# A change to a kernel

A Trainium2 kernel in raw Bass. Each change is traced through the code before it is run; then its result is given, and at the end why.

## The inputs

From the reference program:

~~~python
kernel_name = 'mk_adaln_ffn_d1_seqx_r4_70ee34'
~~~

The reference program's inputs, by name, type and shape:

~~~text
x: float32 [64, 64, 512]
itok_B_0_7: int32 [64]
fside_8xS_0: float32 [8, 64]
L0_cond_weights: float32 [8, 64, 64]
L0_ffn_gate_weight: float32 [16, 512]
L0_ffn_expert_bias: float32 [16]
L0_ffn_gate_proj: float32 [16, 256, 512]
L0_ffn_up_proj: float32 [16, 256, 512]
L0_ffn_down_proj: float32 [16, 512, 256]
L0_ffn_shared_gate: float32 [256, 512]
L0_ffn_shared_up: float32 [256, 512]
L0_ffn_shared_down: float32 [512, 256]
~~~

## The kernel

This version passes the check below. Parts that the changes do not touch are left out, as marked.

~~~python
from contextlib import ExitStack
import concourse.bass as bass
from concourse import mybir
F32 = mybir.dt.float32
F32R = mybir.dt.float32r
F16 = mybir.dt.float16
I32 = mybir.dt.int32
U32 = mybir.dt.uint32
ALU = mybir.AluOpType
ACT = mybir.ActivationFunctionType
AX = mybir.AxisListType
P = 128
B, C, H = 64, 64, 512
N = B * C
NT = N // P
E, TOPK = 16, 4
NG, GS, TOPG = 4, 4, 2
SCALING = 2.5
I = 256
HK, IK = H // P, I // P
UP = HK * 2 * I
EW = UP + IK * H
BC = 8
NB = NT // BC
BE = BC * E
SPLITS = 3
NS = 8
# ... lines 28 to 34 stand in the diff
QUADS = 4
Q = P // QUADS
DUO_TILES = 2
SPREADS = QUADS + 1
WRING = 2 * RING
SP_PACK = 4
SP_BITS = 6
PAD_SETS = 4
PADS = PAD_SETS * P
PIECES = 3
PW = EW // PIECES
LAST_PIECE = (2 * SPLITS - 1) * PIECES - 1
# ... lines 47 to 50 left out
X_CHUNK = 4
# ... lines 52 to 54 left out
               10: ("words",), 11: ("columns",), 12: ("tables",), 14: ("read_words",), 15: ("read_sp_words",),
               22: ("fill_idx",)}
ENTRY_STEPS = {9: (0,), 11: (1,), 13: (2, 3), 14: (4,), 15: (5,), 16: (6, 7), 17: (8, 9), 18: (10, 11), 19: (12, 13),
               20: (14, 15)}
N_GROUPS = NT // ENTRIES
# ... lines 60 to 77 stand in the diff
FIRST_GATHER = 20
GATHERS = {20: (0, 1), 21: (2, 3), 22: (4, 5), 23: (6, 7), 25: (8, 9), 26: (10, 11), 27: (12, 13)}
class Tile:
    def __init__(self, rnd, slot):
        self.rnd, self.slot = rnd, slot
    def __add__(self, d):
        return Tile(self.rnd + (self.slot + d) // RING, (self.slot + d) % RING)
    def done(self, d=0):
        return self.rnd * RING + (self.slot + d)
def tile_at(n):
    return Tile(n // RING, n % RING)
def run_tiles(eng, first, head, rounds, tail, step):
    for n in range(first, first + head):
        step(tile_at(n), n, n - first)
    start = first + head
# ... lines 93 to 97 left out
    for n in range(start, start + tail):
        step(tile_at(n), n, n - start)
def build(nc, x, itok, fside, cond_w, gate_w, expert_bias, ffn_w, out):
    x_rows = x.rearrange("b c t -> (b c) t")
    h_rows = nc.dram_tensor("h_rows", [N + PADS, H + E], F32).ap()
    with ExitStack() as ctx:
        def sb(name, shape, dt=F32):
            return ctx.enter_context(nc.sbuf_tensor(name, shape, dt))
# ... lines 106 to 109 left out
        ident = sb("ident", [P, P])
        before = sb("before", [P, P])
        ones = sb("ones", [P, P])
        key16 = sb("key16", [P, E])
        group_c = sb("group_c", [P, BC, NG])
        iota_tile = sb("iota_tile", [P, NRP])
        lane_q = sb("lane_q", [P, P, DUO], F16)
        tile_q = sb("tile_q", [P, NRP, DUO], F16)
        token_no = sb("token_no", [P, NT])
# ... lines 119 to 125 stand in the diff
        fside2 = sb("fside2", [NS, 2 * C])
        bias_tok = sb("bias_tok", [P, NT])
        gate_sb = sb("gate_sb", [P, HK * E])
        ebias = sb("ebias", [P, E])
        raw_w = sb("raw_w", [P, 2 * EW])
        with nc.sbuf_tensor("kept_w", [P, SPLITS * 2 * EW], F32) as kept_w:
            pass
        split_w = sb("split_w", [P, SPLITS * 2 * EW], F32R)
        cond_sb = sb("cond_sb", [P, NS * C])
        x_ring = sb("x_ring", [P, RING, H])
        cw_ring = sb("cw_ring", [P, RING, P])
        tok_ring = sb("tok_ring", [P, RING, H + E])
        w_ring = sb("w_ring", [P, WRING, E])
        aT = sb("aT", [P, 2, H])
        xT_hi = sb("xT_hi", [P, 2, H], F32R)
        xT_lo = sb("xT_lo", [P, 2, H], F32R)
# ... lines 142 to 144 left out
        y_ring = sb("y_ring", [P, YRING, H])
        x_duo = x_ring[:].rearrange("p (d w) h -> p d (w h)", w=DUO_TILES).rearrange(
            "p d (j w e) -> p d j w e", j=QUADS, w=DUO_TILES)
        zeros = y_ring[:].rearrange("p r h -> p (r h)")[:, 0:H + E]
        scores = sb("scores", [P, NT * E])
        def home(flat, size):
            at = [0]
# ... lines 152 to 165 left out
        in_cw = home(cw_ring[:].rearrange("p s c -> p (s c)"), RING * P)
        in_x = home(x_ring[:].rearrange("p s h -> p (s h)"), RING * H)
# ... lines 168 to 190 left out
        tiles_e = sb("tiles_e", [P, E])
        pairs1 = in_cw([P, E, E])
        pairs2 = in_cw([P, E, E])
        e_tmp = in_cw([P, 13, E])
# ... lines 195 to 218 stand in the diff
        sp_rows = sb("sp_rows", [1, NRP])
        sp_pairs = sb("sp_pairs", [1, NRP // 2])
        sp_word = sb("sp_word", [1, NRP // SP_PACK], I32)
        slot_e = cond_sb
# ... lines 223 to 226 left out
        entry = sb("entry", [P, ENTRY_RING, PAIRS // DUO, NRP, DUO], F16)
        table = sb("table", [P, NR])
        table_up = sb("table_up", [P, NR])
        table_pad = sb("table_pad", [P, NR])
        idx_all = sb("idx_all", [P, NR], U32)
        psT = [ps(f"psT{i}") for i in range(2)]
        psGU = [ps(f"psGU{i}") for i in range(2)]
        psY = [ps(f"psY{i}") for i in range(2)]
# ... lines 235 to 240 left out
        itok_loaded = sem("itok_loaded")
# ... lines 242 to 268 left out
        tables_ready = sem("tables_ready")
        words_summed = sem("words_summed")
        order_ready = sem("order_ready")
        words_ready = sem("words_ready")
        sp_words_summed = sem("sp_words_summed")
# ... lines 274 to 279 left out
        scattered = [sem(f"scattered{s}") for s in range(YRING)]
# ... lines 281 to 292 left out
        down_done = sem("down_done")
        y_ready = sem("y_ready")
        SMALL = 2 * 16
        TURNS = (NR - RING) // (2 * RING) * 2
        FFN = (0, NT + NR - RING * TURNS - 1, TURNS, 1)
        EARLY = (0, NT + 2 * RING, TURNS - 2, NR - RING * TURNS)
        LAST = NT + NR - 1
        def split_slot(raw_piece, split_piece):
            at = split_piece * PW
            return (raw_w[:, bass.ds(raw_piece * PW, PW)], split_w[:, bass.ds(at, PW)],
                    split_w[:, bass.ds(at + EW, PW)])
        def first_piece(turn, j):
            return split_slot(turn % 2 * PIECES + j, turn * 2 * PIECES + j)
        def y_round(t):
            return t.rnd * (RING // YRING) + t.slot // YRING
        def rows(t, ap):
            return ap[bass.ds(t.done() * P, P), 0:H]
        def shared_tile(n):
            return (n - KEPT_IN_X) % NT
        def kept_xT(tile):
            if tile >= NT - KEPT_IN_X:
                return x_ring[:, tile % RING, :]
            at = (1 + tile // KEPT) * 2 * EW + KEPT_ORDER[tile % KEPT] * H
            return kept_w[:, at:at + H]
        def is_shared(n):
            return n is not None and n < NT
# ... lines 319 to 325 stand in the diff
            sp.dma_start(gate_sb[:], gate_w).then_inc(small_loaded, 16)
            sp.dma_start(ebias[:], expert_bias.partition_broadcast(P)).then_inc(small_loaded, 16)
            def load_x(n):
                t = tile_at(n)
                sp.wait_ge(cond_done, t.done(1 - RING))
                sp.dma_start(x_ring[:, t.slot, :], rows(t, x_rows)).then_inc(x_in[t.slot], 16)
            for n in range(NT):
                t = tile_at(n)
                if n + RING < NT:
                    load_x(n + RING)
                if n == SHARED_LOAD:
                    sp.dma_start(raw_w[:, 0:EW], ffn_w[E]).then_inc(shared_loaded, 16)
                sp.wait_ge(h_ready, n + 1)
                sp.dma_start(rows(t, h_rows), tok_ring[:, t.slot, 0:H]).then_inc(h_stored[t.slot], 16)
            def load_raw(turn, odd):
                expert = sp.value_load(order[0:1, bass.ds(turn, 1)], min_val=0, max_val=E - 1)
                sp.dma_start(raw_w[:, bass.ds(odd * EW, EW)],
                             ffn_w[bass.ds(expert, 1), :, :].rearrange("o p w -> (o p) w")
                             ).then_inc(raw_loaded, 16)
            def shuffle(t, n, w_slot, tiles):
                if n is None or n >= NT + RING:
                    sp.wait_ge(turned, t.done(tiles - NT - RING))
                    sp.sem_inc(sp_clear, 1)
                for k in range(tiles):
                    sp.wait_ge(gathered[t.slot + k], (t.rnd - (NT // RING - 1)) * 16)
                    sp.sem_inc(sp_clear, 1)
                duo = t.slot // DUO_TILES
                for quad in range(QUADS):
                    q = quad * Q
                    x_part = x_duo[q:q + Q, duo, :, 0:tiles, :]
                    sp.dma_start(x_part.rearrange("b j w e -> b (j w) e") if tiles == DUO_TILES else x_part[:, :, 0, :],
                                 tok_ring[:, t.slot:t.slot + tiles, quad * P:(quad + 1) * P]
                                 ).then_inc(shuffled[duo], 16)
                sp.dma_start(w_ring[:, w_slot:w_slot + tiles, :], tok_ring[:, t.slot:t.slot + tiles, H:H + E]
                             ).then_inc(shuffled[duo], 16)
            def shared_step(t, n):
                if n in RAW_LOADS:
                    turn = RAW_LOADS[n]
                    if turn == 1:
                        sp.wait_ge(order_ready, 1)
                    else:
                        sp.wait_ge(low_done, PIECES * (turn - 1))
                        sp.wait_ge(raw_loaded, 16 * (turn - 1))
                    load_raw(turn, turn % 2)
            kept = []
            def routed_step(t, n):
                k = t.slot % SP_PACK
                if k == 0:
                    kept[:] = [sp.value_load(sp_word[0:1, bass.ds(
                        t.rnd * (RING // SP_PACK) + (t.slot // SP_PACK - NT // SP_PACK), 1)])]
                word = (kept[0] >> (SP_BITS * k)) & ((1 << SP_BITS) - 1)
                with sp.If(word):
                    turn = (word >> 1).with_bounds(min_val=0, max_val=E)
                    with sp.If(turn):
                        sp.wait_ge(low_done, (turn + 1) * PIECES)
                        sp.sem_inc(sp_clear, 1)
                        sp.wait_ge(raw_loaded, (turn + 1) * 16)
# ... lines 383 to 389 stand in the diff
                    sp.sem_inc(sp_clear, 1)
                sp.wait_ge(y_ready, t.done(1))
                sp.sem_inc(scatter_ok, 1)
            def step(t, n, j):
                if t.slot % DUO_TILES == 0:
                    if n is None:
                        shuffle(t + SHUFFLE_AHEAD, None, (j + SHUFFLE_AHEAD) % WRING, DUO_TILES)
                    else:
                        spread_from = EARLY_AHEAD if n <= NT else SHUFFLE_AHEAD
                        spread_to = EARLY_AHEAD if n < NT else SHUFFLE_AHEAD
                        for m in range(n + spread_from, n + spread_to + 1, DUO_TILES):
                            if NT <= m <= LAST:
                                shuffle(tile_at(m), m, m % WRING, 1 if m == LAST else DUO_TILES)
                if is_shared(n):
                    shared_step(t, n)
                else:
                    if n == NT:
                        sp.wait_ge(sp_words_ready, 1)
                    routed_step(t, n)
            run_tiles(sp, *EARLY, step)
        @block.gpsimd
        def _(pool):
# ... lines 412 to 417 left out
            link(pool.affine_select(out=ident[:], in_=ident[:], compare_op=ALU.not_equal, fill=1.0,
# ... lines 419 to 422 left out
            iota(part_no[:], [[0, 1]], 0, 1)
            pool.sem_inc(consts, 1)
            def late_consts():
                link(pool.affine_select(out=before[:], in_=ones[:], compare_op=ALU.is_gt, fill=0.0,
                                        base=0, pattern=[[1, P]], channel_multiplier=-1))
                iota(key16[:], [[-1, E]], E, 0)
                iota(group_c[:], [[0, BC], [-1, NG]], TOPG, 0)
                iota(iota_tile[:], [[1, NRP]], 0, 0)
                iota(pad_rows[:], [[0, NRP // PAD_SETS], [P, PAD_SETS]], N - N // 2, 1)
                half = NT // 2
                iota(token_no[:, 0:half], [[P, half]], -N // 2, 1)
                iota(token_no[:, half:NT], [[P, half]], 1, 1)
                pool.sem_inc(consts, 1)
                iota(lane_q[:], [[1, P], [0, DUO]], 0, 0)
# ... lines 437 to 450 stand in the diff
                subjects = [pool.value_load(itok_row[0:1, 2 * n + half:2 * n + half + 1]) & (NS - 1)
                            for half in range(2)]
                if n == 0:
                    pool.wait_ge(cond_loaded, 16)
                elif n >= RING:
                    pool.wait_ge(cond_done, n + 1 - RING)
                for half, subject in enumerate(subjects):
# ... lines 458 to 463 left out
                elif n == PAD_STORES:
                    clear_pads()
            def gather(r):
                if r >= RING:
                    pool.wait_ge(shuffled[r % RING // DUO_TILES], 16 * SPREADS * (r // RING))
                pool.indirect_dma_start(tok_ring[:, r % RING, :], None, h_rows[:, :],
# ... lines 470 to 475 stand in the diff
            for n in range(NT):
                s = n % YRING
                pool.wait_ge(y_ready, n + 1)
                pool.wait_ge(x_copied[n // X_CHUNK], 16)
                pool.dma_start(rows(tile_at(shared_tile(n)), out), y_ring[:, s, :], accum_op=ALU.add
                               ).then_inc(scattered[s], 16)
                if n == WEIGHTS_STORE:
                    pool.wait_ge(weights_ready, NB)
                    pool.dma_start(h_rows[0:N, H:H + E].rearrange("(c p) e -> p c e", p=P), weights_te[:]
                                   ).then_inc(weights_stored, 16)
                if n == FIRST_GATHER:
                    pool.wait_ge(weights_stored, 16)
                    pool.wait_ge(slots_ready, 1)
                    for s in range(YRING):
                        pool.wait_ge(scattered[s], 16)
# ... lines 491 to 495 left out
            for s in range(YRING):
                pool.wait_ge(scattered[s], 16 * (NT // YRING + 1))
            for r in range(NR):
                if r + AHEAD < NR:
                    gather(r + AHEAD)
                pool.wait_ge(scatter_ok, r + 1)
                scatter(r)
            for s in range(YRING):
# ... lines 504 to 509 stand in the diff
                act.dma_start(x_ring[:, n, :], rows(tile_at(n), x_rows)).then_inc(x_in[n], 16)
            act.wait_ge(blank, 2)
            act.activation(warm[:], ones[:, 0:1], ACT.Sigmoid)
            def copy_x(k):
                first = shared_tile(k * X_CHUNK)
                chunk = slice(first * P, (first + X_CHUNK) * P)
# ... lines 516 to 520 left out
            def copy_xT(t, n):
                if n is not None and n <= 2:
                    act.wait_ge(a_xT_ready, NT if n == 2 else shared_tile(n) + 1)
                elif not is_shared(n):
                    act.wait_ge(turned, t.done(1 - NT))
                if n is None or n >= 2:
                    act.wait_ge(gu_done, t.done(-1))
                xT = kept_xT(shared_tile(n)) if is_shared(n) else psT[t.slot % 2][:]
                act.activation(xT_hi[:, t.slot % 2, :], xT, ACT.Copy).then_inc(xhi_ready, 1)
            for n in range(NT + 2):
                t = tile_at(n)
                if n < NT:
                    act.wait_ge(cond_done, n + 1)
                    if n >= RING:
                        act.wait_ge(h_stored[t.slot], t.rnd * 16)
# ... lines 536 to 538 left out
                if 1 <= n <= NT:
                    act.wait_ge(a_xposed, n)
                    act.activation(kept_xT(n - 1), psT[(n + 1) % 2][:], ACT.Copy).then_inc(a_xT_ready, 1)
# ... lines 542 to 553 left out
            def copy_hidT(t, n):
                act.wait_ge(hid_xposed, t.done(1))
                if n is None or n >= 2:
                    act.wait_ge(down_done, t.done(-1))
                act.activation(hidT_hi[:, t.slot % 2, :], psH[:, 0:I], ACT.Copy).then_inc(hidhi_ready, 1)
            def copy_y(t, n):
                s = t.slot % YRING
                act.wait_ge(down_done, t.done(1))
                if n == 0:
                    for k in range(1, YRING):
                        act.wait_ge(scattered[k], 16)
                act.wait_ge(scattered[s], (y_round(t) + 1) * 16)
                act.activation(y_ring[:, s, :], psY[t.slot % 2][:], ACT.Copy).then_inc(y_ready, 1)
            def next_weights(t, word):
                turn = (word >> 8) & 31
                raw_piece, split_piece = word & 7, (word >> 3) & 31
                def piece(k):
# ... lines 571 to 573 left out
                with act.If(turn):
# ... lines 575 to 578 left out
                    with act.If(more_pieces):
                        act.wait_ge(down_done, t.done(-1))
# ... lines 581 to 594 left out
            def step(t, n, j):
                if n is None or n >= 3:
                    copy_y(t + -3, None if n is None else n - 3)
                if n is None or 0 < n < LAST:
# ... lines 599 to 601 left out
                if not is_shared(n):
                    word = act.value_load(act_word[0:1, bass.ds(t.done(-NT), 1)])
                act.wait_ge(gu_done, t.done(1))
                if n is None or n >= 2:
                    act.wait_ge(hid_ready, t.done(-1))
                act.activation(silu[:, t.slot % 2, :], psGU[t.slot % 2][:, 0:I], ACT.Silu
# ... lines 608 to 612 left out
                if not is_shared(n):
                    next_weights(t, word)
                elif n in HIGHS:
# ... lines 616 to 618 left out
                    act.wait_ge(xT_ready, KEPT_IN_X + (turn - 1) * KEPT + (j + 1) * (KEPT // PIECES))
                    split_high(turn, j)
                if n in X_COPIES:
                    copy_x(X_COPIES[n])
# ... lines 623 to 629 stand in the diff
            pe.wait_ge(blank, 2)
            for _ in range(WARM_UP):
                pe.matmul(psM[:, 0:P], ones[:], ones[:], start=True, stop=True)
            pe.wait_ge(consts, 1)
            def bias():
                pe.wait_ge(subj_ready, 1)
                subj = subj1h[:, :].rearrange("n (c two) -> n two c", two=2)
                for half in range(2):
                    mm = pe.matmul(psH[:, half * NT:(half + 1) * NT], fside2[:], subj[:, half, :],
                                   start=True, stop=True)
                mm.then_inc(bias_ps, 1)
            def transposes(dst, src, parts):
                for k in range(parts):
                    mm = pe.transpose(dst[:, k * P:(k + 1) * P], src[:, k * P:(k + 1) * P], ident[:])
                return mm
            def positions(b):
# ... lines 646 to 651 left out
                mm = pe.matmul(psM[:, 0:BE], ones[:], cum[:, b * BC:(b + 1) * BC, :].rearrange("p c e -> p (c e)"),
                               start=False, stop=True)
                if b == NB - 1:
                    mm = pe.matmul(psM[:, BE:BE + E], ones[:], cum[:, NT, :], start=True, stop=True)
                mm.then_inc(pos_done, 1)
            for n in range(NT + 2):
                t = tile_at(n)
                if n < NT:
                    pe.wait_ge(x_in[t.slot], (t.rnd + 1) * 16)
# ... lines 661 to 663 left out
                    pe.matmul(psY[n % 2][:], cw_ring[:, t.slot, :], x_ring[:, t.slot, :],
# ... lines 665 to 667 left out
                elif n == 2:
                    pe.wait_ge(small_loaded, SMALL)
                if 1 <= n <= NT:
# ... lines 671 to 673 left out
                    transposes(psT[(n - 1) % 2], tok_ring[:, (n - 1) % RING, 0:H], HK).then_inc(a_xposed, 1)
                if n >= 2:
# ... lines 676 to 679 left out
                    for k in range(HK):
                        mm = pe.matmul(psGU[n % 2][:, 0:E], xT[:, k * P:(k + 1) * P],
                                       gate_sb[:, k * E:(k + 1) * E], start=(k == 0), stop=(k == HK - 1))
                    mm.then_inc(logits_done, 1)
                if n in PE_POS:
# ... lines 685 to 706 stand in the diff
                    pe.wait_ge(hidT_ready, t.done())
                transposes(psH, hid[:, t.slot % 2, :], IK).then_inc(hid_xposed, 1)
            def weights(t, n):
                if is_shared(n):
                    return lambda col: split_w[:, col:col + H], None
                word = pe.value_load(pe_word[0:1, bass.ds(t.done(-NT), 1)])
                at = pe.snap((word >> 6).with_bounds(min_val=0, max_val=SPLITS - 1) * (2 * EW))
                return lambda col: split_w[:, bass.ds(at + col, H)], word & 63
            def split_product(dst, high, low, slot, parts, w, col):
                for k in range(parts):
                    c = slice(k * P, (k + 1) * P)
                    for a, at in ((high, 0), (high, EW), (low, 0)):
                        mm = pe.matmul(dst, a[:, slot, c], w(at + col + k * H), start=(k == 0 and a is high and at == 0),
                                       stop=(k == parts - 1 and a is low))
                return mm
            def gate_up(t, n, w, needed):
                if needed is not None:
                    pe.wait_ge(low_done, needed)
                pe.wait_ge(xT_ready, t.done(1))
                if n is None or n >= 2:
                    pe.wait_ge(hid_ready, t.done(-1))
                split_product(psGU[t.slot % 2][:], xT_hi, xT_lo, t.slot % 2, HK, w, 0).then_inc(gu_done, 1)
            def down(t, n, w):
                pe.wait_ge(hidT_ready, t.done(1))
                if n is None or n >= 2:
                    pe.wait_ge(y_ready, t.done(-1))
                split_product(psY[t.slot % 2][:], hidT_hi, hidT_lo, t.slot % 2, IK, w, UP).then_inc(down_done, 1)
            def fill_slots(g):
# ... lines 735 to 738 left out
                for q in range(PAIRS):
                    d, half = q // DUO, q % DUO
                    mm = pe.matmul(psM[:, 0:NRP], lane1h[:, s, d, :, half], entry[:, s, d, :, half],
                                   start=(g == 0 and q == 0), stop=(g == N_GROUPS - 1 and q == PAIRS - 1),
                                   skip_group_check=True)
                mm.then_inc(table_done, 1)
# ... lines 745 to 748 left out
            def step(t, n, j):
# ... lines 750 to 753 left out
                elif n == 1:
                    pe.wait_ge(scored, NT)
                at, needed = weights(t, n)
                kept.append(at)
                gate_up(t, n, kept[-1], needed)
                if n != 0:
                    xpose_hid(t + -1, None if n is None else n - 1)
                if n in PE_POS_FFN:
# ... lines 762 to 769 stand in the diff
                if n is None or n >= 2:
                    down(t + -2, None if n is None else n - 2,
                         kept[-3] if j >= 2 else weights(t + -2, None if n is None else n - 2)[0])
            run_tiles(pe, *FFN, step)
            xpose_hid(tile_at(LAST), LAST)
            for n in (LAST - 1, LAST):
                down(tile_at(n), n, weights(tile_at(n), n)[0])
        @block.vector
        def _(v):
            count = [0]
            def put(ins):
                count[0] += 1
                ins.then_inc(dve, 1)
            def settle():
                v.wait_ge(dve, count[0])
            def link(ins):
                put(ins)
                settle()
            def tt(o, a, b, op):
                put(v.tensor_tensor(o, a, b, op))
            def ts(o, a, s1, s2, op0, op1=None):
                if op1 is None:
                    put(v.tensor_scalar(o, a, s1, s2, op0))
                else:
                    put(v.tensor_scalar(o, a, s1, s2, op0, op1))
            def stt(o, a, scalar, b, op0, op1):
                put(v.scalar_tensor_tensor(out=o, in0=a, scalar=scalar, in1=b, op0=op0, op1=op1))
            def per_chunk(ap, n):
                return ap.rearrange("p (c n) -> p c n", n=n)
            def spread(ap, n):
                return ap.unsqueeze(2).to_broadcast([ap.shape[0], ap.shape[1], n])
            def over_chunks(ap, chunks):
                return ap.unsqueeze(1).to_broadcast([ap.shape[0], chunks, ap.shape[1]])
            v.memset(ident[:], 0.0).then_inc(blank, 1)
            v.memset(ones[:], 1.0).then_inc(blank, 1)
            v.memset(cw_ring[:], 0.0).then_inc(blank, 1)
            v.memset(zeros, 0.0).then_inc(blank, 1)
            v.wait_ge(consts, 1)
            v.wait_ge(fside_loaded, 2 * 16)
            v.tensor_scalar(subj1h[:], itok8[:], part_no[0:NS, 0:1], None, ALU.is_equal).then_inc(subj_ready, 1)
# ... lines 810 to 813 left out
            put(v.memset(beats[:], 0.0))
            for k in range(3):
                put(v.memset(ties[k][:], 0.0))
            put(v.memset(mask[:], 0.0))
# ... lines 818 to 827 stand in the diff
            def route_groups(b):
                v.wait_ge(scored, (b + 1) * BC)
                tt(per_chunk(masked[:], E), per_chunk(batch(scores, b), E), over_chunks(ebias[:], BC), ALU.add)
                settle()
                four = masked[:].rearrange("p (g j) -> p g j", j=GS)
                tt(pair_sums[:, :, 0:3], four[:, :, 0:3], four[:, :, 1:4], ALU.add)
                tt(pair_sums[:, :, 3:5], four[:, :, 0:2], four[:, :, 2:4], ALU.add)
                tt(pair_sums[:, :, 5:6], four[:, :, 0:1], four[:, :, 3:4], ALU.add)
                settle()
                put(v.tensor_reduce(group_sum[:], pair_sums[:], AX.X, ALU.max))
                settle()
                sums = per_chunk(group_sum[:], NG)
                for d in range(1, NG):
                    last = d + (NG + 1) * (NG - 1 - d)
                    tt(beats[:, :, d:last + 1:NG + 1], sums[:, :, d:NG], sums[:, :, 0:NG - d], ALU.is_gt)
                settle()
                put(v.tensor_reduce(group_up[:], beats[:].rearrange("p c (a b) -> p c a b", b=NG), AX.X, ALU.add))
                put(v.tensor_reduce(group_down[:], beats[:].rearrange("p c (a b) -> p c b a", b=NG), AX.X, ALU.add))
                settle()
                tt(group_down[:], group_down[:], group_c[:], ALU.add)
                settle()
                tt(group_up[:], group_up[:], group_down[:], ALU.is_ge)
                settle()
                stt(four, spread(group_up[:].rearrange("p c g -> p (c g)"), GS), -BIG, four, ALU.mult, ALU.add)
# ... lines 852 to 879 left out
            def count_slots(b):
                chosen = mask[:, b, :, :]
                part0, part1 = cum_part
                tt(part0[:, NG:, :], chosen[:, NG:, :], chosen[:, NG - 1:-1, :], ALU.add)
                settle()
                tt(part1[:, NG:, :], part0[:, NG:, :], part0[:, NG - 2:-2, :], ALU.add)
                settle()
                tt(part0[:, NG:, :], part1[:, NG:, :], part1[:, NG - 4:-4, :], ALU.add)
                settle()
                v.tensor_tensor(cum[:, b * BC + 1:(b + 1) * BC + 1, :], part0[:, NG:, :],
                                cum[:, b * BC:b * BC + 1, :].to_broadcast([P, BC, E]), ALU.add).then_inc(cum_ready, 1)
                v.wait_ge(cum_ready, b + 1)
            def route_weights(b):
                num = per_chunk(w_num[:], E)
                tt(num, mask[:, b, NG:, :], per_chunk(batch(scores, b), E), ALU.mult)
                settle()
                put(v.tensor_reduce(w_sum[:], num, AX.X, ALU.add))
                settle()
                ts(w_sum[:], w_sum[:], 1e-20, None, ALU.add)
                settle()
                put(v.reciprocal(w_sum[:], w_sum[:]))
                settle()
                tt(num, num, spread(w_sum[:], E), ALU.mult)
                settle()
                v.tensor_scalar(weights_te[:, b * BC:(b + 1) * BC, :], num, SCALING, None, ALU.mult
                                ).then_inc(weights_ready, 1)
            def read_positions(b):
# ... lines 907 to 914 stand in the diff
            def of_e(ap):
                return ap.unsqueeze(2).to_broadcast([P, E, E])
            def of_j(ap):
                return ap.unsqueeze(1).to_broadcast([P, E, E])
            def expert_ranks():
                read_positions(NB - 1)
                ts(tiles_i[:], total, float(P - 1), None, ALU.add)
                stt(size_key[:], total, float(E), key16[:], ALU.mult, ALU.add)
                settle()
                ts(tiles_i[:], tiles_i[:], P.bit_length() - 1, None, ALU.logical_shift_right)
                tt(pairs1[:], of_j(size_key[:]), of_e(size_key[:]), ALU.is_gt)
                settle()
                put(v.tensor_copy(tiles_e[:], tiles_i[:]))
                put(v.tensor_reduce(rank, pairs1[:], AX.X, ALU.add))
                settle()
            def expert_turns():
                ts(used2, tiles_e[:], 0.0, 2.0, ALU.is_gt, ALU.mult)
                ts(used, tiles_e[:], 0.0, None, ALU.is_gt)
                settle()
                put(v.tensor_reduce(n2[:], used2, AX.X, ALU.add))
                put(v.tensor_reduce(n_used[:], used, AX.X, ALU.add))
                settle()
                ts(big, rank, 4.0, n2[:, 0:1], ALU.mult, ALU.is_lt)
                ts(e0, rank, -2.0, n2[:, 0:1], ALU.mult, ALU.add)
                ts(span, rank, 4.0, n2[:, 0:1], ALU.mult, ALU.subtract)
# ... lines 940 to 946 left out
            def expert_starts():
# ... lines 948 to 955 left out
                tt(not_last, used, is_last, ALU.subtract)
                ts(odd_i, odd_i, 1, None, ALU.bitwise_and)
                ts(third_i, third_i, 8, None, ALU.logical_shift_right)
                settle()
                put(v.tensor_reduce(start, pairs1[:], AX.X, ALU.add))
                stt(third, third_i, -float(SPLITS), turn, ALU.mult, ALU.add)
                settle()
            def expert_keys():
                tt(end, start, tiles_e[:], ALU.add)
                ts(before_start, start, -1.0, None, ALU.add)
                stt(key, turn, -float(PIECES), start, ALU.mult, ALU.add)
                ts(base, third, float(2 * PIECES * 8), None, ALU.mult)
                settle()
                stt(key, key, 64.0, used, ALU.add, ALU.mult)
                stt(base, odd_i, float(PIECES), base, ALU.mult, ALU.add)
                settle()
                tt(pairs2[:], pairs2[:], of_j(key), ALU.mult)
                settle()
            def expert_words():
                put(v.tensor_reduce(prep, pairs2[:], AX.X, ALU.max))
                ts(tmp, turn, float(PIECES), -float(2 * PIECES + 64), ALU.mult, ALU.add)
                stt(act_k, turn, 256.0, base, ALU.mult, ALU.add)
                ts(level, turn, float(PIECES), 1.0, ALU.mult, ALU.add)
                ts(pe_k, turn, float(PIECES), float(PIECES), ALU.mult, ALU.add)
                ts(key, turn, 2.0, n_used[:, 0:1], ALU.add, ALU.is_le)
                settle()
# ... lines 982 to 988 stand in the diff
                settle()
                stt(prep_end, prep, float(PIECES - 1), before_start, ALU.add, ALU.min)
                settle()
                tt(tmp, prep, prep_end, ALU.subtract)
                settle()
                ts(act_more, tmp, float(PIECES - 1), 8192.0, ALU.add, ALU.mult)
# ... lines 995 to 1023 stand in the diff
                v.tensor_copy(words[:], psT[0][0:1, 0:3 * NR]).then_inc(words_ready, 1)
            def read_sp_words():
                v.wait_ge(sp_words_summed, 1)
                put(v.tensor_copy(sp_rows[:], psT[1][0:1, 0:NRP]))
                settle()
                twos = sp_rows[:].rearrange("o (q w) -> o q w", w=2)
                base2 = float(1 << SP_BITS)
                stt(sp_pairs[:], twos[:, :, 1], base2, twos[:, :, 0], ALU.mult, ALU.add)
# ... lines 1032 to 1035 left out
            def token_slots():
                in_batches = slot_e[:].rearrange("p (b c e) -> p b c e", c=BC, e=E)
                ts(first_slot[:], start, float(P), 1.0, ALU.mult, ALU.add)
                settle()
                tt(per_chunk(slot_e[:], E), per_chunk(pos[:], E), over_chunks(first_slot[:], NT), ALU.add)
                settle()
                tt(in_batches, in_batches, mask[:, :, NG:, :], ALU.mult)
                settle()
            def top_slots():
                for c in range(NT):
                    put(v.max(top8[:, c, :], slot_e[:, c * E:(c + 1) * E]))
# ... lines 1047 to 1071 left out
            def split_low(turn, j):
                raw, high, low = first_piece(turn, j)
                v.wait_ge(high_ready, PIECES * turn + j + 1)
                v.tensor_tensor(low, raw, high.bitcast(F32), ALU.subtract).then_inc(low_done, 1)
# ... lines 1076 to 1085 left out
            def split_x(t, n):
                v.wait_ge(xhi_ready, t.done(1))
                xT = kept_xT(shared_tile(n)) if is_shared(n) else psT[t.slot % 2][:]
                v.tensor_tensor(xT_lo[:, t.slot % 2, :], xT, xT_hi[:, t.slot % 2, :].bitcast(F32),
                                ALU.subtract).then_inc(xT_ready, 1)
            def turn_x(t):
                v.wait_ge(xT_ready, t.done(-1))
                v.wait_ge(shuffled[t.slot // DUO_TILES], (t.rnd - (NT // RING - 1)) * 16 * SPREADS)
# ... lines 1094 to 1096 left out
            def split_hid(t):
                v.wait_ge(hidhi_ready, t.done(1))
                v.tensor_tensor(hidT_lo[:, t.slot % 2, :], psH[:, 0:I], hidT_hi[:, t.slot % 2, :].bitcast(F32),
                                ALU.subtract).then_inc(hidT_ready, 1)
            def mix(t, n, w_slot, expert):
                v.wait_ge(silu_ready, t.done(1))
                if n is None or n >= 2:
                    v.wait_ge(hid_xposed, t.done(-1))
                half = t.slot % 2
                gate, up = silu[:, half, :], psGU[half][:, I:2 * I]
                if expert is None:
                    ins = v.tensor_tensor(hid[:, half, :], gate, up, ALU.mult)
                else:
                    ins = v.scalar_tensor_tensor(out=hid[:, half, :], in0=gate,
# ... lines 1111 to 1113 left out
            def next_weights(word):
                level = (word >> 12) & 63
                raw_piece, split_piece = (word >> 4) & 7, (word >> 7) & 31
                def piece(k):
# ... lines 1118 to 1121 left out
                    v.tensor_tensor(low, raw, high.bitcast(F32), ALU.subtract).then_inc(low_done, 1)
# ... lines 1123 to 1175 left out
            def step(t, n, j):
                expert = None
                if n == NT:
                    v.wait_ge(words_ready, 1)
                    v.wait_ge(low_done, PIECES * SPLITS)
                if not is_shared(n):
                    word = v.value_load(dve_word[0:1, bass.ds(t.done(-NT), 1)])
# ... lines 1183 to 1192 left out
                if not is_shared(n):
                    next_weights(word)
# ... lines 1195 to 1207 left out
            route_groups(2)
            top_experts(2)
            chosen_experts(2)
            read_positions(1)
# ... lines 1212 to 1218 stand in the diff
           L0_ffn_shared_down):
    import numpy as np
    import concourse.bacc as bacc
    from concourse.bass_utils import run_bass_kernel_spmd as run
    def columns(w):
        e, n, k = w.shape
        return w.transpose(0, 2, 1).reshape(e, k // P, P, n).transpose(0, 2, 1, 3)
    def quad_columns(w):
        e, n, k = w.shape
# ... lines 1228 to 1233 left out
    ffn_w = np.concatenate([gate_up, columns(down).reshape(E + 1, P, IK * H)], axis=2)
    arrays = {
        "x": np.ascontiguousarray(x),
        "itok": np.ascontiguousarray(itok_B_0_7),
# ... lines 1238 to 1250 left out
~~~

## The check

Each version is built for the chip and then run in the instruction-level simulator with its race detector on. The run must end, and the outputs must be finite and agree with the reference within bounds. A version can fail by a data race, a semaphore race, a deadlock, NaN or inf, wrong values, a read of memory that it has not written, or a refusal by the build. The simulator fills memory that was never written with NaN and refuses most reads of bytes that still belong to an earlier tile.

## Change 1, to the kernel above

~~~diff
--- before.py
+++ after.py
@@ -28,7 +28,7 @@
 NR = (N * TOPK + E * (P - 1)) // P
 NRP = NR + NR % 2
 RING = 8
-YRING = 4
+YRING = 8
 AHEAD = 14
 SHUFFLE_AHEAD = 10
 EARLY_AHEAD = 8
@@ -60,18 +60,18 @@
 PE_POS = {18: 0, 26: 1}
 PE_POS_FFN = {1: 2, 3: 3}
 PE_WORDS = 13
-PE_SP_WORDS = 14
 SHARED_LOAD = 8
 SHARED_HIGH = {16: 0, 19: 1, 22: 2}
 PAD_STORES = 10
 PAIR_TABLES = 4
+EXPERT_ROWS = 9
 KEPT_IN_X = RING
 KEPT = 2 * EW // H
 KEPT_ORDER = [k * (KEPT // 2) + 2 * j + i for j in range(PIECES) for k in range(2) for i in range(2)]
 HIGHS = {17: (1, 0), 18: (1, 1), 19: (1, 2), 24: (2, 0), 28: (2, 1), 31: (2, 2)}
 LOWS = {21: ((1, 0),), 23: ((1, 1),), 24: ((1, 2),), 26: ((2, 0),), 29: ((2, 1),), 31: ((2, 2),)}
 RAW_LOADS = {14: 1, 15: 2, 23: 3, 31: 4}
-WARM_UP = 12
+WARM_UP = 8
 X_COPIES = {1: 1, 5: 2, 9: 3, 13: 4, 17: 5, 21: 6, 25: 7}
 FIRST_X_COPY = 30
 WEIGHTS_STORE = 3
@@ -119,7 +119,6 @@
         warm = sb("warm", [P, 1])
         pad_rows = sb("pad_rows", [P, NRP])
         part_no = sb("part_no", [P, 1])
-        place_k = sb("place_k", [E, 2])
         itok_row = sb("itok_row", [1, B], I32)
         itok8 = sb("itok8", [NS, B], I32)
         subj1h = sb("subj1h", [NS, B])
@@ -195,24 +194,14 @@
         e_int = sb("e_int", [P, 2, E], I32)
         n2 = sb("n2", [P, 1])
         n_used = sb("n_used", [P, 1])
-        ROWS = 12
-        e_rows = sb("e_rows", [P, ROWS, E])
-        e_prod = in_cw([E, ROWS, E])
-        e_cols = sb("e_cols", [E, ROWS])
-        (USED, NOT_LAST, START, END, TURN, PREP, PREP_END,
-         ACT_K, DVE_K, PE_K, ACT_MORE, DVE_MORE) = range(ROWS)
-        sp_raw = sb("sp_raw", [P, E])
-        raw_prod = sb("raw_prod", [E, E])
-        raw_col = sb("raw_col", [E, 1])
-        begun = in_x([E, NR])
-        over = in_x([E, NR])
-        running = in_x([E, NR])
-        first = in_x([E, NRP])
-        from_prep = in_x([E, NR])
-        preparing = in_x([E, NR])
-        piece_no = in_x([E, NR])
-        prep_ends = in_x([E, NRP])
-        takes = sb("takes", [E, E + SPLITS + 2])
+        FROM, HEIGHT, TO, DEPTH, ACT_W, DVE_W, PE_W, ORDER_W, SP_W = range(EXPERT_ROWS)
+        RUN, FIRST, PREPARE, TAKE, PIECE, LAST_PREP = 0, 1, 2, 3, 4, 6
+        e_all = sb("e_all", [P, EXPERT_ROWS, P // E, E])
+        e_prod = in_x([P, EXPERT_ROWS, P])
+        e_cols = sb("e_cols", [P, EXPERT_ROWS])
+        rise = in_x([P, NRP])
+        fall = in_x([P, NRP])
+        steps = in_x([P, NRP])
         order = sb("order", [1, E + SPLITS + 2], I32)
         words = sb("words", [1, 3 * NR], I32)
         act_word, dve_word, pe_word = [words[:, k * NR:(k + 1) * NR] for k in range(3)]
@@ -319,7 +308,6 @@
         block = ctx.enter_context(nc.Block())
         @block.sync
         def _(sp):
-            sp.dma_start(itok_row[:], itok.unsqueeze(0)).then_inc(itok_loaded, 16)
             sp.dma_start(cond_sb[:], cond_w).then_inc(cond_loaded, 16)
             sp.dma_start(itok8[:], itok.partition_broadcast(NS)).then_inc(fside_loaded, 16)
             sp.dma_start(fside2[:], fside).then_inc(fside_loaded, 16)
@@ -383,7 +371,7 @@
                         sp.sem_inc(sp_clear, 1)
                         load_raw(turn + 2, turn & 1)
                     with sp.If(word & 1):
-                        for d in range(1, YRING):
+                        for d in range(1, PAD_SETS):
                             before_t = t + -d
                             sp.wait_ge(scattered[before_t.slot % YRING], (y_round(before_t) + 2) * 16)
                             sp.sem_inc(sp_clear, 1)
@@ -437,14 +425,10 @@
                 iota(tile_q[:], [[1, NRP], [0, DUO]], 0, 0)
                 pool.sem_inc(consts, 1)
             def clear_pads():
-                for k in range(2):
-                    pads = slice(N + k * (PADS // 2), N + (k + 1) * (PADS // 2))
-                    pool.dma_start(h_rows[pads, :].rearrange("(s p) e -> p s e", p=P),
-                                   zeros.unsqueeze(1).to_broadcast([P, PAD_SETS // 2, H + E])
-                                   ).then_inc(scattered[2 * k], 16)
-                    pool.dma_start(out[pads, :].rearrange("(s p) e -> p s e", p=P),
-                                   zeros[:, 0:H].unsqueeze(1).to_broadcast([P, PAD_SETS // 2, H])
-                                   ).then_inc(scattered[2 * k + 1], 16)
+                for k in range(PAD_SETS):
+                    pads = slice(N + k * P, N + (k + 1) * P)
+                    pool.dma_start(h_rows[pads, :], zeros).then_inc(scattered[2 * k], 16)
+                    pool.dma_start(out[pads, :], zeros[:, 0:H]).then_inc(scattered[2 * k + 1], 16)
             pool.wait_ge(blank, 4)
             pool.wait_ge(itok_loaded, 16)
             for n in range(NT):
@@ -470,6 +454,9 @@
                                         bass.IndirectOffsetOnAxis(idx_all[:, r:r + 1], 0)
                                         ).then_inc(gathered[r % RING], 16)
             def scatter(r):
+                if r >= PAD_SETS:
+                    n = NT + r - PAD_SETS
+                    pool.wait_ge(scattered[n % YRING], 16 * (n // YRING + 2))
                 pool.indirect_dma_start(out[:, :], bass.IndirectOffsetOnAxis(idx_all[:, r:r + 1], 0),
                                         y_ring[:, r % YRING, :], None, compute_op=ALU.add
                                         ).then_inc(scattered[r % YRING], 16)
@@ -504,6 +491,7 @@
                 pool.wait_ge(scattered[s], 16 * ((NT + NR + YRING - 1 - s) // YRING + 1))
         @block.scalar
         def _(act):
+            act.dma_start(itok_row[:], itok.unsqueeze(0)).then_inc(itok_loaded, 16)
             for n in range(RING):
                 if n == 2:
                     act.wait_ge(cond_loaded, 16)
@@ -623,7 +611,8 @@
             act.activation(warm[:], ones[:, 0:1], ACT.Silu)
             run_tiles(act, *FFN, step)
             copy_hidT(tile_at(LAST), LAST)
-            for n in range(LAST - 2, LAST + 1):
+            act.wait_ge(y_ready, LAST - 1)
+            for n in (LAST - 1, LAST):
                 copy_y(tile_at(n), n)
         @block.tensor
         def _(pe):
@@ -685,22 +674,14 @@
                     positions(PE_POS[n])
             def word_tables():
                 pe.wait_ge(tables_ready, 1)
-                def sums(at, *terms):
-                    for k, (column, rows_e) in enumerate(terms):
-                        mm = pe.matmul(psT[0][0:1, at:at + rows_e.shape[1]], column, rows_e[:, :],
-                                       start=(k == 0), stop=(k == len(terms) - 1))
-                    return mm
-                def col(k):
-                    return e_cols[:, k:k + 1]
-                sums(0, (col(ACT_K), preparing), (place_k[:, 0:1], piece_no), (col(ACT_MORE), prep_ends[:, 0:NR]))
-                sums(NR, (part_no[0:E, 0:1], running), (col(DVE_K), preparing), (place_k[:, 1:2], piece_no),
-                     (col(DVE_MORE), prep_ends[:, 0:NR]))
-                sums(2 * NR, (col(PE_K), running))
-                sums(3 * NR, (part_no[0:E, 0:1], takes)).then_inc(words_summed, 1)
-            def sp_table():
-                pe.matmul(psT[1][0:1, 0:NRP], e_cols[:, USED:USED + 1], first[:], start=True, stop=False)
-                pe.matmul(psT[1][0:1, 0:NRP], raw_col[:], prep_ends[:], start=False, stop=True
-                          ).then_inc(sp_words_summed, 1)
+                def word(bank, at, row, n):
+                    return pe.matmul(psT[bank][0:1, at:at + n], e_cols[:, row:row + 1], steps[:, 0:n],
+                                     start=True, stop=True)
+                word(0, 0, ACT_W, NR)
+                word(0, NR, DVE_W, NR)
+                word(0, 2 * NR, PE_W, NR)
+                word(0, 3 * NR, ORDER_W, E + SPLITS + 2).then_inc(words_summed, 1)
+                word(1, 0, SP_W, NRP).then_inc(sp_words_summed, 1)
             def xpose_hid(t, n):
                 pe.wait_ge(hid_ready, t.done(1))
                 if n is None or n >= 1:
@@ -762,8 +743,6 @@
                     positions(PE_POS_FFN[n])
                 elif n == PE_WORDS:
                     word_tables()
-                elif n == PE_SP_WORDS:
-                    sp_table()
                 if is_shared(n):
                     for g in ENTRY_STEPS.get(n - 1, ()):
                         fill_slots(g)
@@ -818,10 +797,18 @@
             put(v.memset(cum_part[0][:], 0.0))
             put(v.memset(cum_part[1][:], 0.0))
             put(v.memset(cum[:, 0, :], 0.0))
-            put(v.memset(place_k[:, 0:1], 9.0))
-            put(v.memset(place_k[:, 1:2], 4096.0 + 16.0 * 9.0))
+            put(v.memset(e_all[:], 0.0))
+            settle()
+            for row in (HEIGHT, DEPTH):
+                put(v.memset(e_all[:, row, FIRST:PIECE + 1, :], 1.0))
+                put(v.memset(e_all[:, row, LAST_PREP, :], 1.0))
+            put(v.memset(e_all[:, ACT_W, PIECE, :], 9.0))
+            put(v.memset(e_all[:, DVE_W, PIECE, :], 4096.0 + 16.0 * 9.0))
             settle()
             v.wait_ge(consts, 3)
+            ts(e_all[:, DVE_W, RUN, :], key16[:], -1.0, float(E), ALU.mult, ALU.add)
+            ts(e_all[:, ORDER_W, TAKE, :], key16[:], -1.0, float(E), ALU.mult, ALU.add)
+            settle()
             v.wait_ge(small_loaded, SMALL)
             def batch(table, b):
                 return table[:, b * BE:(b + 1) * BE]
@@ -907,8 +894,11 @@
                 v.wait_ge(pos_done, b + 1)
                 v.tensor_copy(batch(pos, b), psM[:, 0:BE]).then_inc(pos_read, 1)
             total = psM[:, BE:BE + E]
-            used, not_last, start, end, turn, prep, prep_end = [e_rows[:, k, :] for k in range(7)]
-            act_k, dve_k, pe_k, act_more, dve_more = [e_rows[:, k, :] for k in range(7, ROWS)]
+            start, turn, prep, prep_end = [e_all[:, FROM, k, :] for k in (RUN, TAKE, PREPARE, LAST_PREP)]
+            used, end, not_last = [e_all[:, row, RUN, :] for row in (HEIGHT, TO, DEPTH)]
+            act_k, act_more = e_all[:, ACT_W, PREPARE, :], e_all[:, ACT_W, LAST_PREP, :]
+            dve_k, dve_more = e_all[:, DVE_W, PREPARE, :], e_all[:, DVE_W, LAST_PREP, :]
+            pe_k, raw_k = e_all[:, PE_W, RUN, :], e_all[:, SP_W, LAST_PREP, :]
             (rank, used2, big, e0, span, tmp, third, turn2, before_start, key, base, level, is_last
              ) = [e_tmp[:, k, :] for k in range(13)]
             odd_i, third_i = e_int[:, 0, :], e_int[:, 1, :]
@@ -982,7 +972,7 @@
                 tt(prep, prep, tmp, ALU.add)
                 stt(pe_k, third, 64.0, pe_k, ALU.mult, ALU.add)
                 ts(base, base, 16.0, None, ALU.mult)
-                stt(sp_raw[:], turn, 2.0, key, ALU.mult, ALU.mult)
+                stt(raw_k, turn, 2.0, key, ALU.mult, ALU.mult)
                 settle()
                 tt(prep, prep, before_start, ALU.min)
                 stt(dve_k, level, 4096.0, base, ALU.mult, ALU.add)
@@ -995,29 +985,30 @@
                 ts(dve_more, tmp, float(PIECES - 1), 262144.0, ALU.add, ALU.mult)
                 settle()
             def expert_columns():
-                tt(e_prod[:], e_rows[0:E, :, :], ident[0:E, 0:E].unsqueeze(1).to_broadcast([E, ROWS, E]), ALU.mult)
-                tt(raw_prod[:], sp_raw[0:E, :], ident[0:E, 0:E], ALU.mult)
+                put(v.tensor_copy(e_all[:, FROM, FIRST, :], start))
+                put(v.tensor_copy(e_all[:, FROM, PIECE, :], prep))
+                put(v.tensor_copy(e_all[:, SP_W, FIRST, :], used))
+                ts(e_all[:, TO, FIRST, :], start, 1.0, None, ALU.add)
+                ts(e_all[:, TO, TAKE, :], turn, 1.0, None, ALU.add)
+                ts(e_all[:, TO, PREPARE:LAST_PREP + 1:2, :],
+                   prep_end.unsqueeze(1).to_broadcast([P, 3, E]), 1.0, None, ALU.add)
+                settle()
+                tt(e_prod[:], e_all[:].rearrange("p r g e -> p r (g e)"),
+                   ident[:].unsqueeze(1).to_broadcast([P, EXPERT_ROWS, P]), ALU.mult)
                 settle()
                 put(v.tensor_reduce(e_cols[:], e_prod[:], AX.X, ALU.add))
-                put(v.tensor_reduce(raw_col[:], raw_prod[:], AX.X, ALU.add))
                 settle()
             def tile_tables():
-                tiles = iota_tile[0:E, 0:NR]
                 def col(k):
                     return e_cols[:, k:k + 1]
-                ts(begun[:], tiles, col(START), col(USED), ALU.is_ge, ALU.mult)
-                ts(over[:], tiles, col(END), col(NOT_LAST), ALU.is_ge, ALU.mult)
-                ts(first[:], iota_tile[0:E, :], col(START), None, ALU.is_equal)
-                ts(from_prep[:], tiles, col(PREP), None, ALU.is_ge)
-                ts(prep_ends[:], iota_tile[0:E, :], col(PREP_END), None, ALU.is_equal)
-                ts(takes[:], iota_tile[0:E, 0:E + SPLITS + 2], col(TURN), None, ALU.is_equal)
-                settle()
-                tt(running[:], begun[:], over[:], ALU.subtract)
-                stt(preparing[:], tiles, col(PREP_END), from_prep[:], ALU.is_le, ALU.mult)
-                settle()
-                v.scalar_tensor_tensor(out=piece_no[:], in0=tiles, scalar=col(PREP), in1=preparing[:],
-                                       op0=ALU.subtract, op1=ALU.mult).then_inc(tables_ready, 1)
-                settle()
+                ts(rise[:], iota_tile[:], col(FROM), col(HEIGHT), ALU.is_ge, ALU.mult)
+                ts(fall[:], iota_tile[:], col(TO), col(DEPTH), ALU.is_ge, ALU.mult)
+                settle()
+                tt(steps[:], rise[:], fall[:], ALU.subtract)
+                settle()
+                piece = slice(PIECE * E, (PIECE + 1) * E)
+                v.scalar_tensor_tensor(out=steps[piece, :], in0=iota_tile[piece, :], scalar=col(FROM)[piece, :],
+                                       in1=steps[piece, :], op0=ALU.subtract, op1=ALU.mult).then_inc(tables_ready, 1)
             def read_words():
                 v.wait_ge(words_summed, 1)
                 v.tensor_copy(order[:], psT[0][0:1, 3 * NR:3 * NR + E + SPLITS + 2]).then_inc(order_ready, 1)
@@ -1212,7 +1203,13 @@
             count_slots(2)
             route_weights(2)
             split_x(tile_at(0), 0)
+            def copy_y(t):
+                s = t.slot % YRING
+                v.wait_ge(down_done, t.done(1))
+                v.wait_ge(scattered[s], (y_round(t) + 1) * 16)
+                v.tensor_copy(y_ring[:, s, :], psY[t.slot % 2][:]).then_inc(y_ready, 1)
             run_tiles(v, *EARLY, step)
+            copy_y(tile_at(LAST - 2))
             split_hid(tile_at(LAST))
 def kernel(x, itok_B_0_7, fside_8xS_0, L0_cond_weights, L0_ffn_gate_weight, L0_ffn_expert_bias,
            L0_ffn_gate_proj, L0_ffn_up_proj, L0_ffn_down_proj, L0_ffn_shared_gate, L0_ffn_shared_up,
~~~

### Trace

1. Hunks in order, without judgement.
 - `YRING` 4 to 8: `y_ring`, `scattered`, `y_round`.
 - Constants: `PE_SP_WORDS` removed, `EXPERT_ROWS = 9`, `WARM_UP` 8.
 - `place_k` removed. `e_rows`, `takes` and the `[E, NR]` tables are replaced by `e_all [P,9,8,16]`, `e_cols [P,9]` and, inside `x_ring`, `e_prod`, `rise`, `fall`, `steps`.
 - The `itok_row` load moves from the sp queue to the act queue.
 - The sp `word & 1` loop uses `PAD_SETS`.
 - `clear_pads`: eight plain DMAs, one per `scattered`.
 - `scatter(r)` gains a wait.
 - The copy of tile LAST-2 moves from act to the vector engine.
 - `word_tables` absorbs `sp_table` (psT[0], psT[1]).
 - Vector set-up, `expert_columns` and `tile_tables` are rewritten.

2. Sizes. N = 4096, NT = 32, NR = 18416//128 = 143, NRP = 144, LAST = 174. `y_round(t)` is now `t.rnd * 1 + t.slot // 8` = n//8. SBUF grows by 8192 B for `y_ring` and 4608 B for `e_all`, less about 1 KiB. Several allocations are left out, so the total cannot be formed. `in_x` goes from 1146 to 1152 + 3·144 = 1584 elements of 4096 per partition; its other users are also left out.

3. Do the `scattered` counts still add up? `clear_pads` gives k = 0..3 on `scattered[2*k]` and `scattered[2*k + 1]`, so all eight reach 16. Tile 0 waits for 1..7 at 16 and then `scattered[0]` at 16, so `zeros` (528 columns, slots 0 and 1) has been read before `y_ring` is overwritten. Tile 8 waits slot 0 at 32, which clear plus tile 0 gives. Before the routed loop the wait is 16·(32//8+1) = 80: clear plus four shared tiles. At the end, slot 0 waits 16·((175+7)//8+1) = 16·23: 22 tiles (0..168) plus the clear. Slot 7 has (175+0)//8 = 21 tiles. Counts agree.

4. Does a deeper ring let two accumulating DMAs touch one row? The Trainium skill's DMA page says an accumulate is a read and a later write with nothing holding the bytes, so the earlier semaphore must be awaited. Pad sets repeat every four tiles. For r = 4, n = 32: `scattered[0]` ≥ 16·(4+2) = 96, reached only by scatter 0. For r = 5, slot 1 at 96, scatter 1. For r = 142, n = 170, slot 2, 16·23: clear plus tiles 2, 10, ..., 170 (22). So r-4 has landed before r is issued.
 On a new expert, tokens may repeat. sp waits for d = 1, 2, 3, then raises `scatter_ok`; pool adds r-4, and earlier scatters were awaited by preceding pool instructions. All four live predecessors are covered.
 Could two scatters share one semaphore in flight? Scatter r+8 is issued after pool passed the wait of r+4, which is scatter r complete. The shared part is held by `copy_y`, which waits for the previous use of its slot. No partial counts mix.

5. `clear_pads` shapes: `h_rows[pads, :]` is [128, 528], `zeros` is [128, 528]; `out[pads, :]` takes 512 columns. k = 3 ends at N + 512 = N + PADS. `pool.wait_ge(blank, 4)` covers the memset. `FIRST_GATHER` waits all eight at 16. The moved `itok_row` load still meets `pool.wait_ge(itok_loaded, 16)`.

6. The LAST-2 copy on the vector engine. It waits `down_done` ≥ 173 and `scattered[4]` ≥ 16·22 (tile 172, round 21; tile 164 brings it there), then raises `y_ready`. Can it raise `y_ready` before act's copy of LAST-3? `down(LAST-2)` only waits `y_ready` ≥ 171, so PE does not order them. But act issues `copy_y(t + -3)` at the start of its step(LAST), before that step's Silu; `mix` on the vector engine waits `silu_ready` ≥ 175. No `mix` follows `run_tiles(v, *EARLY, step)`, so it lies inside the loop and precedes the new copy. ScalarE is strict FIFO, so the count is 172 first and 173 after.
 Afterwards act waits `y_ready` ≥ LAST-1 = 173 before copying LAST-1. Order of increments is fixed.

7. Deadlock there? PE reaches `down(LAST-2)` in step(LAST), needing `split_hid` of LAST-2, inside the vector loop. `xpose_hid(LAST)` needs `hid_ready` 175 and `hidT_ready` 174, both from the loop. `down(LAST)` needs `y_ready` 173, the new copy, and `split_hid(LAST)` after it; that needs act's `copy_hidT(LAST)`, which precedes act's new wait. No cycle. Bank: tile 172 uses psY[0], `down(LAST-1)` writes psY[1]; psY[0] is rewritten only after the 173 wait. PSUM to SBUF on VectorE is legal.

8. Are the `e_all` tables the same function? Partition p = 16·g + e picks group g through `ident`, the product being reduced over 128. All partitions hold expert values, since totals come from a `ones` matmul.
 RUN: (tile ≥ start)·used − (tile ≥ end)·not_last, the old `running`. FIRST: start and start+1, heights 1. TAKE: turn and turn+1. PREPARE: prep to prep_end+1. LAST_PREP: prep_end and prep_end+1. The slice `PREPARE:LAST_PREP + 1:2` is 2, 4, 6. Groups 5 and 7 have height and depth 0.
 Could prep_end+1 fall below prep and leave −1? `tt(prep, prep, before_start, ALU.min)` followed by a min of prep+2 with `before_start` gives prep_end ≥ prep; start 0 gives −1 and −1, contributing 0.
 PIECE is multiplied by tile − prep on partitions 64..79; every operand starts at 64, one quadrant.

9. Weights. ACT_W: `act_k`, 9, `act_more`. DVE_W: RUN is −key16+16 = e, then `dve_k`, 4240, `dve_more`. PE_W: `pe_k`. ORDER_W TAKE: e. SP_W: used on FIRST, `raw_k` on LAST_PREP. These equal the removed `sums` and `sp_table` terms. psT[0] spans 3·143+21 = 450 columns ≤ 512; psT[1] 144. Each word is one `start=True, stop=True` matmul, so clearing bits in the bank harms no open sum.

10. First writes and ordering. `put(v.memset(e_all[:], 0.0))` and `settle()` precede the constant rows; `key16` is read after `v.wait_ge(consts, 3)`. `expert_columns` settles before `e_prod` and before the reduce. `tile_tables` settles before the final multiply, whose increment is `tables_ready`; the dropped `settle()` has no later vector reader of `steps`.

11. Does `e_prod` or `steps` overwrite kept xT in `x_ring`? Kept tiles 24..31 serve n = 0..7, and columns run at 11, after the vector engine has passed `xhi_ready` for those tiles. The next writer is the shuffle from n = 24, which waits `gathered`; the gathers need `slots_ready`. PE reads `steps` at n = 13 and the vector engine waits `words_summed` at 14, `sp_words_summed` at 15. The line raising `slots_ready` is left out; `fill_idx` at 22 comes later.

12. Weighing. No printed line yields a fault. The riskiest access is the accumulating scatter under the deeper ring, closed by `pool.wait_ge(scattered[n % YRING], 16 * (n // YRING + 2))`; next is the vector copy of LAST-2, closed through `silu_ready`. What remains uncertain is the unformed SBUF total and the hidden `in_x` users. The forecast is a pass.

Verdict before the run: it passes the check (chance of passing: 82 in 100).

### Result

The version passed the check. It also gave the right result on a Trainium2 chip.

## Why change 1 passed

A near version failed with a data race:

~~~text
RaceCondition: Single-core race (core 0)
READ(out) without proper synchronization with prior op WRITE(out) that updates scattered2 to 368, but this READ only waited on scattered2 >= 352. Both are SDMA packets (numbered per (queue, engine) ring, over the whole run, in the order their producers registered them): prior is packet #322 on SWDGE queue 0 (qPoolDynamic) engine 0; current is packet #326 on SWDGE queue 0 (qPoolDynamic) engine 0: same ring (engine 0), but no packet from #322 up to (not including) #326 carries DMB, and a bit on the later packet itself orders nothing before it. Remedy: DMB on the earlier packet (or one between th [cut]
[cut]
~~~

From that version to this one:

~~~diff
--- before.py
+++ after.py
@@ -372,5 +372,5 @@
                         load_raw(turn + 2, turn & 1)
                     with sp.If(word & 1):
-                        for d in range(1, YRING):
+                        for d in range(1, PAD_SETS):
                             before_t = t + -d
                             sp.wait_ge(scattered[before_t.slot % YRING], (y_round(before_t) + 2) * 16)
@@ -455,4 +455,7 @@
                                         ).then_inc(gathered[r % RING], 16)
             def scatter(r):
+                if r >= PAD_SETS:
+                    n = NT + r - PAD_SETS
+                    pool.wait_ge(scattered[n % YRING], 16 * (n // YRING + 2))
                 pool.indirect_dma_start(out[:, :], bass.IndirectOffsetOnAxis(idx_all[:, r:r + 1], 0),
                                         y_ring[:, r % YRING, :], None, compute_op=ALU.add
~~~

An accumulating scatter reads rows of `out` and writes them later. The DMA skill page says nothing holds those bytes in between, so the earlier DMA's semaphore must be awaited.

Pads recur: `iota(pad_rows[:], [[0, NRP // PAD_SETS], [P, PAD_SETS]], N - N // 2, 1)` gives tile r and tile r + 4 the same set.

With `YRING = 4`, `copy_y` of tile n waited on `scattered[s]` until the scatter four tiles earlier, the previous use of that slot, had landed. The raised `y_ready` then led through sp to `scatter_ok`. With eight slots that wait reaches back eight tiles, and sp's own waits on `scattered` run only under `sp.If(word & 1)`.

The near version lacked `pool.wait_ge(scattered[n % YRING], 16 * (n // YRING + 2))`. Its message fits r = 138 (n = 170) and r = 142 (n = 174), likely the pair, four packets apart: #322 and #326. The first brings `scattered2` to 16·23 = 368. The reader had only the 352 that `copy_y` of tile 170 requires. At r = 142 the added line demands 368.

sp's loop can shrink to `range(1, PAD_SETS)`, because the pool wait covers distance four and, in pool order, everything older.

The trace in hindsight. The forecast was right. Step 4 decided it: the pad sets' period of four, the accumulate's read and later write, and the pool wait at 96 for r = 4 and 368 for r = 142. Step 8's "start 0 gives −1 and −1" is not shown: the printed `min` lines only keep `prep` and `prep_end` at −1 or below, which still contributes 0. The run settles for the simulator, and the chip run supports, the doubts of step 2 (SBUF total and other `in_x` users, left out) and step 11 (the line raising `slots_ready`, left out). Steps 6 and 7 placed `mix` and the earlier `split_hid` calls inside the vector loop, partly by inference from left-out lines.

To carry over. When a buffer ring that feeds accumulating DMAs is deepened, check whether its reuse wait was also what ordered DMAs hitting the same destination rows. Compare the new ring depth with the period at which those rows recur.
